# A change to a kernel

A Trainium2 kernel in raw Bass. Each change is traced through the code before it is run; then its result is given, and at the end why.

## The inputs

From the reference program:

~~~python
kernel_name = 'mk_adaln_attn_ffn_d1_seqx_r8_5ad9c4'
~~~

The reference program's inputs, by name, type and shape:

~~~text
x: float32 [128, 32, 256]
cond_2048: float32 [128, 256]
L0_cond_rms_weight: float32 [256]
L0_cond_Wk: float32 [256, 256]
L0_cond_Wo: float32 [256, 256]
L0_cond_ln_gamma: float32 [256]
L0_cond_ln_beta: float32 [256]
L0_attn_W_attn: float32 [256, 768]
L0_attn_b_attn: float32 [768]
L0_attn_W_proj: float32 [256, 256]
L0_attn_b_proj: float32 [256]
L0_cond2_W_ih: float32 [256, 768]
L0_cond2_W_hh: float32 [256, 768]
L0_cond2_b_ih: float32 [768]
L0_cond2_b_hh: float32 [768]
L0_ffn_weight: float32 [256, 256]
L0_ffn_scale_weight: float32 [256]
L0_ffn_bias: float32 [256]
~~~

## The kernel

This version passes the check below. Parts that the changes do not touch are left out, as marked.

~~~python
from contextlib import ExitStack
import numpy as np
import concourse.bass as bass
from concourse import mybir
ALU = mybir.AluOpType
ACT = mybir.ActivationFunctionType
AX_X = mybir.AxisListType.X
F32 = mybir.dt.float32
I32 = mybir.dt.int32
F32R = mybir.dt.float32r
B, S, E = 128, 32, 256
NH, HD = 32, 8
NBLK = 8
P = 128
C = E // P
TB = P // S
GT = 4
GB = GT * TB
NG = B // GB
NT = B // TB
# ... lines 21 to 25 left out
GC = GT * P
GH = 2
TH = GT // GH
# ... lines 29 to 42 left out
def shape_constants():
# ... lines 44 to 46 left out
    fill = np.tile(np.where(causal, 0.0, MASKED - (k - q) * slope), (TB, 1))
    keep = np.tile(causal.astype(np.float32), (TB, 1))
    key = np.tile(np.exp((np.arange(S) - (S - 1)) * slope), P // S)[:, None]
    member = np.zeros((P, MH), np.float32)
    share = np.zeros((P, GC), np.float32)
# ... lines 52 to 58 left out
NCONST = K_SHARE + GC
def adaln_attn_gru_ffn(nc, x_tok, x_feat, cond_t, wkwo, wqkv, wp, wih, whh, wf, vecs, rows, consts, v_dram, out):
    ctx = ExitStack()
    with ctx:
        def sb(name, shape, dt=F32):
            return ctx.enter_context(nc.sbuf_tensor(name, shape, dt))
        def sem(name):
            return ctx.enter_context(nc.semaphore(name))
        xf = sb("xf", [P, C, NG, S, GB])
        yT_r = [sb(f"yT_r{k}", [P, C, GC], F32R) for k in range(2)]
# ... lines 69 to 75 stand in the diff
        blk_pair = sb("blk_pair", [P, C, NBLK, 2, GB])
        ssq = sb("ssq", [P, 1])
        dotq = sb("dotq", [P, 1])
        rinv = sb("rinv", [P, 1])
        cs = sb("cs", [P, 1])
        cT = sb("cT", [1, P])
        cmx = sb("cmx", [1, GB])
        csum = sb("csum", [1, GB])
        ra = sb("ra", [P, MH])
        share_r = sb("share_r", [P, GC], F32R)
        proj_r = sb("proj_r", [P, E], F32R)
        st = sb("st", [P, GT, 6])
        mv = sb("mv", [P, GT, 2])
        rstd = sb("rstd", [P, GT])
        centre = sb("centre", [P, GT])
        minus_half = sb("minus_half", [P, GT])
        minus_one = sb("minus_one", [P, GT])
        carrier = sb("carrier", [P, 3])
# ... lines 94 to 100 stand in the diff
        brz = sb("brz", [P, 4])
        row = sb("row", [P, NROW, E])
        bq = sb("bq", [P, C])
        b_out = sb("b_out", [P, C])
# ... lines 105 to 112 stand in the diff
            kbd = attention_only.enter_context(nc.sbuf_tensor("kbd", [P, C, KH, GC], F32))
            vbd = attention_only.enter_context(nc.sbuf_tensor("vbd", [P, HG + 1, GH, TB, TH * VW], F32))
            qn = attention_only.enter_context(nc.sbuf_tensor("qn", [P, 2, C, GC], F32))
            kn = attention_only.enter_context(nc.sbuf_tensor("kn", [P, C, GC], F32))
# ... lines 117 to 124 stand in the diff
        zg = sb("zg", [P, C, B])
        zc = sb("zc", [P, C, B])
        zh = sb("zh", [P, C, B])
        npre = sb("npre", [P, C, B])
        ng = sb("ng", [P, C, B])
        ost = sb("ost", [P, 2, C, 4 * B])
        x_r = [sb(f"x_r{k}", [P, C, S * B], F32R) for k in range(2)]
        h_r = [sb(f"h_r{k}", [P, 2, C, 4 * B], F32R) for k in range(2)]
        ident = kst[:, K_ID:K_ID + P]
        keep = kst[:, K_KEEP:K_KEEP + S].bitcast(I32)
# ... lines 135 to 137 left out
        ps_s = ctx.enter_context(nc.psum_tensor("ps_s", [P, 1024], F32))
        ps_t = ctx.enter_context(nc.psum_tensor("ps_t", [P, 1024], F32))
        ps_o = ctx.enter_context(nc.psum_tensor("ps_o", [P, 512], F32))
        ps_m = ctx.enter_context(nc.psum_tensor("ps_m", [P, 512], F32))
        ps_a = ctx.enter_context(nc.psum_tensor("ps_a", [P, 1024], F32))
# ... lines 143 to 149 left out
        warm_zeros = sem("warm_zeros")
# ... lines 151 to 191 left out
        bv_mm = sem("bv_mm")
# ... lines 193 to 199 left out
        k_in = [sem("k_in0"), sem("k_in1")]
        v_in = [sem("v_in0"), sem("v_in1")]
        sc_mm = sem("sc_mm")
        sc_out = sem("sc_out")
        sc_max = sem("sc_max")
        sc_sub = [sem("sc_sub_dve"), sem("sc_sub_pool")]
        sc_exp = sem("sc_exp")
        pt_mm = sem("pt_mm")
        pt_out = sem("pt_out")
        pv_mm = sem("pv_mm")
# ... lines 210 to 216 stand in the diff
        g_r = sem("g_r")
        g_z = sem("g_z")
        g_n = sem("g_n")
        n_filled = sem("n_filled")
        s_r = sem("s_r")
        s_z = sem("s_z")
        zc_done = sem("zc_done")
        zh_done = sem("zh_done")
        rh_done = sem("rh_done")
        npre_done = sem("npre_done")
        n_done = sem("n_done")
        nz_done = sem("nz_done")
        h_done = sem("h_done")
        w_hi = sem("w_hi")
        w_lo = sem("w_lo")
        x_hi = sem("x_hi")
        x_lo = sem("x_lo")
        h_hi = sem("h_hi")
        h_lo = sem("h_lo")
        f_mm = sem("f_mm")
        f_out = sem("f_out")
# ... lines 238 to 243 stand in the diff
            return {"r": ps_s, "z": ps_t, "n": ps_a}[which][:, m * 512:(m + 1) * 512]
        def slot_of(which, m, t):
            return (t - FILL_OFFSET[which, m]) % 4
        def gate_part(which, m, t):
            slot = slot_of(which, m, t)
            return gate_bank(which, m)[:, slot * B:(slot + 1) * B]
        def x_pair(x, c, u):
            return x[:, c, 2 * u * B:(2 * u + 2) * B]
        def step_pair(c, u):
            return xf[:, c, :, 2 * u:2 * u + 2, :].rearrange("p g t b -> p t g b")
# ... lines 254 to 259 left out
        def _(sp):
            sp.dma_start(xf[:, :, 0, :, :].rearrange("p c t b -> p c (t b)"), x_feat[0]).then_inc(l_xf0[0], DMA)
# ... lines 262 to 265 left out
            sp.dma_start(xg[:, :, :], x_group(0)).then_inc(l_xg, DMA)
            sp.dma_start(w_qkv[:, :, :], wqkv).then_inc(l_attn, DMA)
            sp.dma_start(xf[:, :, 1, :, :].rearrange("p c t b -> p c (t b)"), x_feat[1]).then_inc(l_xf0[1], DMA)
            sp.dma_start(w_p[:, :, :], wp).then_inc(l_attn, DMA)
            sp.dma_start(xf[:, :, 2, :, :].rearrange("p c t b -> p c (t b)"), x_feat[2]).then_inc(l_xf0[2], DMA)
            for dst, src in ((w_ih, wih), (w_hh, whh), (w_f, wf)):
# ... lines 272 to 278 left out
            def save_v(k, half):
                sp.dma_start(v_dram[bass.ds(k, 1), half, :, :, :].rearrange("o h p n -> p (o h) n"),
                             vn[:, half, :, :]).then_inc(v_saved, DMA)
            def load_v(k, half):
                for h in range(HG):
                    sp.dma_start(vbd[32 * h:32 * h + 32, h, half, :, :],
                                 v_dram[bass.ds(k, 1), half, h, :, :].rearrange("o (b s) n -> s (o b) n", b=TB)
                                 ).then_inc(v_in[half], DMA)
            sp.wait_ge(z_done, 2)
            sp.dma_start(xg[:, :, :], x_group(1)).then_inc(l_xg, DMA)
# ... lines 289 to 297 left out
            def group_loads(g, norm_ahead, cond_ahead):
                if cond_ahead:
                    sp.wait_ge(blk_sum, C * g + 3 * C)
                    sp.dma_start(xf[:, :, bass.ds(g + 3, 1), :, :].rearrange("p c o t b -> p c (o t b)"),
                                 x_feat[bass.ds(g + 3, 1), :, :, :].rearrange("o p c n -> (o p) c n")
                                 ).then_inc(l_xf, DMA)
                if norm_ahead:
                    sp.wait_ge(z_done, 2 * g + 4)
                    sp.dma_start(xg[:, :, :], x_group(g + 2)).then_inc(l_xg, DMA)
# ... lines 307 to 321 left out
            for g in range(NG - 3):
                group_loads(g, True, True)
            group_loads(NG - 3, True, False)
            group_loads(NG - 2, False, False)
# ... lines 326 to 328 left out
            def store_last(half):
                f = QUADS - 1
                cols = slice(2 * half * B, (2 * half + 2) * B)
                sp.wait_ge(f_out, 4 * C * f + 4 * half + 4)
                sp.dma_start(out[f, :, :, cols], ost[:, f % 2, :, cols]).then_inc(stored[f % 2][half], DMA)
            for f in range(QUADS - 1):
                for m in range(C):
                    store(f, m)
            store_last(0)
            store_last(1)
            for q in range(2):
                for m in range(C):
# ... lines 341 to 347 stand in the diff
            nc.gpsimd.memset(proj_r[:, :].bitcast(F32), 0.0).then_inc(proj_zero, 1)
            nc.gpsimd.memset(kbd[:, :, :, :], 0.0).then_inc(zeroed, 1)
            pool.wait_ge(pool_consts, 3)
            def inverse_std(k):
                pool.wait_ge(bn_done, 2 * k + 2)
                pool.wait_ge(y_done, GT * k)
                nc.gpsimd.tensor_tensor(rstd[:, :], mv[:, :, 1], eps_t[:, :], ALU.add).then_inc(eps_added, 1)
                nc.gpsimd.tensor_tensor(centre[:, :], mv[:, :, 0], minus_one[:, :], ALU.mult).then_inc(mean_neg, 1)
                pool.wait_ge(eps_added, k + 1)
                nc.gpsimd.tensor_tensor(rstd[:, :], rstd[:, :], minus_half[:, :], ALU.pow).then_inc(std_done, 1)
# ... lines 358 to 363 left out
            def rest_of_y(k):
                for c in range(C):
                    pool.wait_ge(yt_hi, C * k + c + 1)
                    pool.wait_ge(yt_out, C * k + c + 1)
                    nc.gpsimd.tensor_tensor(yT_r[1][:, c, :], yT[:, c, :], yT_r[0][:, c, :],
                                            ALU.subtract).then_inc(yt_lo, 1)
            def block_sums(k):
                pool.wait_ge(l_xf, DMA * (k - 2))
                pool.wait_ge(kw_mm, k)
                for c in range(C):
                    four = xf[:, c, k, :, :].rearrange("p (n a w) b -> p n a w b", a=2, w=2)
                    nc.gpsimd.tensor_tensor(blk_pair[:, c, :, :, :], four[:, :, :, 0, :], four[:, :, :, 1, :],
                                            ALU.add).then_inc(blk_half, 1)
                for c in range(C):
                    pool.wait_ge(blk_half, C * (k - 3) + c + 1)
                    nc.gpsimd.tensor_tensor(blkT[:, c, :, :].rearrange("p b n -> p n b"), blk_pair[:, c, :, 0, :],
                                            blk_pair[:, c, :, 1, :], ALU.add).then_inc(blk_sum, 1)
# ... lines 381 to 386 left out
            def softmax_shift(n):
                _, kept, shifted, m = halves(n % 2)[1]
                pool.wait_ge(sc_max, 2 * n + 2)
                nc.gpsimd.tensor_tensor(shifted, kept, m.unsqueeze(2).to_broadcast([P, NH // 2, S]),
                                        ALU.subtract).then_inc(sc_sub[1], 1)
            softmax_shift(0)
            for g in range(NG):
                for i in range(GT):
                    n = GT * g + i
                    if i == 0 and g + 1 < NG:
                        rest_of_y(g + 1)
                    if i == 0 and g + 2 < NG:
                        inverse_rms(g + 2)
                    if n + 1 < NT:
                        softmax_shift(n + 1)
                    if i == 1 and g + 3 < NG:
                        block_sums(g + 3)
                    if i == 2 and g + 2 < NG:
                        inverse_std(g + 2)
        @block.scalar
        def _(act):
            def copy_out(dst, src):
                return nc.scalar.activation(dst, src, ACT.Copy)
            def cond_out(k, bank, first=False):
# ... lines 411 to 414 left out
                copy_out(kw_sb[:, :, :].rearrange("p a e -> p (a e)"), bank).then_inc(kw_out, 1)
            def round_proj(k, first=False):
# ... lines 417 to 421 left out
                copy_out(proj_r[0:MH, :], proj_ps).then_inc(proj_hi, 1)
# ... lines 423 to 425 left out
            def normalise_tokens(k, tiles=range(GT)):
# ... lines 427 to 438 left out
            def q_chunk(k, m):
                act.wait_ge(q_mm, C * k + m + 1)
                if m == 0 and k >= 2:
                    act.wait_ge(sc_mm, 2 * GT * (k - 1))
                nc.scalar.activation(qn[:, k % 2, m, :], ps_a[:, m * GC:(m + 1) * GC], ACT.Identity,
                                     bias=bq[:, m:m + 1], scale=SCALE).then_inc(q_out, 1)
            def k_chunk(k, m):
                act.wait_ge(k_mm, C * k + m + 1)
                if m == 0 and k >= 1:
                    for half in range(GH):
# ... lines 449 to 458 left out
            def softmax_exp(n, p):
                for h in range(2):
                    act.wait_ge(sc_sub[h], n + 1)
                    part = sc[:, p, h * 512:(h + 1) * 512]
                    nc.scalar.activation(part, part, ACT.Exp).then_inc(sc_exp, 1)
            def probs_out(n):
                for h in range(2):
                    act.wait_ge(pt_mm, 2 * n + h + 1)
                    act.wait_ge(pv_mm, n)
                    copy_out(pT[:, h * HW:(h + 1) * HW, :].rearrange("p q n -> p (q n)"),
# ... lines 469 to 475 stand in the diff
            cond_exp(0)
            round_proj(0, first=True)
            act.wait_ge(l_attn, 2 * DMA)
# ... lines 479 to 484 stand in the diff
            transpose_out(0)
            act.wait_ge(w_ready, 1)
            q_chunk(0, 0)
            q_chunk(0, 1)
            cond_exp(1)
            k_chunk(0, 0)
            k_chunk(0, 1)
            v_half(0, 0)
            v_half(0, 1)
            round_proj(1)
# ... lines 495 to 497 left out
            def tile_step(g, i):
                n = GT * g + i
                last_group = g + 1 == NG
                if i == 0 and not last_group:
                    transpose_out(g + 1)
                if i == 1 and g + 2 < NG:
# ... lines 504 to 513 left out
                if i == 1 and g + 2 < NG:
                    round_proj(g + 2)
                if i == 2 and not last_group:
                    v_half(g + 1, 0)
                    v_half(g + 1, 1)
                if i == 3 and g + 2 < NG:
                    normalise_tokens(g + 2)
                if n + 1 < NT:
                    softmax_exp(n + 1, (n + 1) % 2)
                if i == 3 and g + 3 < NG:
                    cond_out(g + 3, ps_a[:, 0:512])
# ... lines 525 to 530 stand in the diff
                    else:
                        copy_out(w_f_r[0][:, :, :], w_f[:, :, :]).then_inc(w_hi, 1)
            for g in range(NG):
                for i in range(GT):
                    tile_step(g, i)
            attn_out(NT - 1)
            def gates(t):
                for gate, dst, mm, done, b0 in (("r", rg, g_r, s_r, 0), ("z", zg, g_z, s_z, 2)):
                    act.wait_ge(mm, t + 1)
                    for c in range(C):
                        nc.scalar.activation(dst[:, c, :], gate_part(gate, c, t), ACT.Sigmoid,
                                             bias=brz[:, b0 + c:b0 + c + 1]).then_inc(done, 1)
                for c in range(C):
                    act.wait_ge(npre_done, C * t + c + 1)
                    nc.scalar.activation(ng[:, c, :], npre[:, c, :], ACT.Tanh).then_inc(n_done, 1)
            def round_state(t):
                f, slot = t // 4, t % 4
                if slot == 0 and f >= 2:
                    act.wait_ge(f_mm, 2 * f - 2)
                act.wait_ge(h_done, C * t + C)
                copy_out(h_r[0][:, f % 2, :, slot * B:(slot + 1) * B], hT[:, t % 2, :, :]).then_inc(h_hi, 1)
            def round_input(u):
# ... lines 553 to 559 stand in the diff
            for t in range(S):
                gates(t)
                round_state(t)
                if t % 2 == 0 and t + 6 < S:
                    round_input(t // 2 + 3)
        @block.vector
        def _(dve):
            def block_sums(k, loaded, n, first=False):
                dve.wait_ge(loaded, n)
                if not first:
                    dve.wait_ge(kw_mm, k)
                for c in range(C):
                    src = xf[:, c, bass.ds(k, 1), :, :].rearrange("p o (n w) b -> p (o n) b w", w=S // NBLK)
                    nc.vector.tensor_reduce(blkT[:, c, :, :].rearrange("p b n -> p n b"), src,
                                            axis=AX_X, op=ALU.add).then_inc(blk_sum, 1)
# ... lines 575 to 578 left out
            def cond_sums(k):
                dve.wait_ge(kw_out, k + 1)
                keys = kw_sb[:, 0, :]
                nc.vector.tensor_tensor_reduce(out=junk[:, 0, :], in0=keys, in1=keys, scale=1.0, scalar=0.0,
                                               op0=ALU.mult, op1=ALU.add, accum_out=ssq[:, :]).then_inc(kw_red, 1)
                nc.vector.tensor_tensor_reduce(out=junk[:, 1, :], in0=keys, in1=wqr[:, :], scale=1.0, scalar=0.0,
                                               op0=ALU.mult, op1=ALU.add, accum_out=dotq[:, :]).then_inc(kw_red, 1)
                dve.wait_ge(kw_red, 2 * k + 2)
                nc.vector.tensor_scalar(rinv[:, :], ssq[:, :], 1.0 / E, EPS, ALU.mult, ALU.add).then_inc(c_mean, 1)
# ... lines 588 to 592 left out
            def cond_shift(k):
# ... lines 594 to 596 left out
                nc.vector.tensor_tensor(cTv, row_ps, cmx[:, :].unsqueeze(2).to_broadcast([1, GB, NBLK]),
                                        ALU.subtract).then_inc(c_sub, 1)
            def cond_normalise(k):
                dve.wait_ge(c_exp, k + 1)
                nc.vector.tensor_reduce(csum[:, :], cTv, axis=AX_X, op=ALU.add).then_inc(c_sum, 1)
# ... lines 602 to 610 left out
            def rest_of_proj(k):
                dve.wait_ge(proj_hi, k + 1)
                nc.vector.tensor_tensor(proj_r[LO_ROW:MH, :], proj_ps[LO_ROW:MH, :], proj_r[LO_ROW:MH, :],
                                        ALU.subtract).then_inc(proj_lo, 1)
            def add_proj(k):
                dve.wait_ge(l_xg, DMA * (k + 1))
                for h in range(2):
# ... lines 618 to 620 left out
                    nc.vector.tensor_tensor(y[:, 2 * h:2 * h + 2, :].rearrange("p t e -> p (t e)"),
                                            xg[:, 2 * h:2 * h + 2, :].rearrange("p t e -> p (t e)"),
                                            ps_a[:, h * 512:(h + 1) * 512], ALU.add).then_inc(z_done, 1)
            def token_stats(k):
                for i in range(GT):
                    dve.wait_ge(z_done, 2 * k + i // 2 + 1)
                    last = nc.vector.bn_stats(st[:, i, :], y[:, i, :])
                last.then_inc(bn_done, 1)
            def mean_and_variance(k):
                dve.wait_ge(bn_done, 2 * k + 1)
                nc.vector.memset(carrier[:, 2:3], 0.0)
                for i in range(GT):
                    last = nc.vector.bn_aggr(mv[:, i, :], st[:, i, :])
                last.then_inc(bn_done, 1)
            def rest_of_weights(m):
                cols = slice(m * E, (m + 1) * E)
                dve.wait_ge(wqkv_hi, m + 1)
                nc.vector.tensor_tensor(w_qkv_r[1][:, :, cols], w_qkv[:, :, cols], w_qkv_r[0][:, :, cols],
                                        ALU.subtract).then_inc(wqkv_lo, 1)
# ... lines 640 to 652 left out
            def softmax_shift(n, p):
                _, kept, shifted, m = halves(p)[0]
                dve.wait_ge(sc_max, 2 * n + 1)
                nc.vector.tensor_tensor(shifted, kept, m.unsqueeze(2).to_broadcast([P, NH // 2, S]),
                                        ALU.subtract).then_inc(sc_sub[0], 1)
            def normalise(n):
                dve.wait_ge(pv_mm, n + 1)
                o5 = ps_o[:, 0:NQ * 40].rearrange("p (q s d) -> p q s d", q=NQ, s=HG + 1)
                nc.vector.reciprocal(rden[:, :].rearrange("p (q s) -> p q s", s=HG),
                                     o5[:, :, HG, 0:HG]).then_inc(den_inv, 1)
                dve.wait_ge(den_inv, n + 1)
                nc.vector.tensor_tensor(
# ... lines 665 to 677 stand in the diff
                1).to_broadcast([P, NH, S])).then_inc(filled, 1)
            cond_scores(0)
            cond_shift(0)
            cond_normalise(0)
            select_blocks(0)
            nc.vector.memset(ones, 0.0).then_inc(filled, 1)
            rest_of_proj(0)
            rest_of_weights(0)
            block_sums(1, l_xf0[1], DMA)
            add_proj(0)
            token_stats(0)
            mean_and_variance(0)
# ... lines 690 to 695 stand in the diff
                last = nc.vector.tensor_copy(slot, key_factor[32 * h:32 * h + 32, :].unsqueeze(1).to_broadcast(
                    [32, GT * TB * NQ, 1]))
            last.then_inc(zeroed, 1)
            cond_sums(1)
            cond_scores(1)
            cond_shift(1)
            cond_normalise(1)
            dve.wait_ge(bv_mm, 1)
            nc.vector.tensor_tensor(b_out[:, :], ps_s[:, 0:C], vec[:, V_BPROJ:V_BPROJ + C],
                                    ALU.add).then_inc(b_out_done, 1)
# ... lines 706 to 715 left out
            nc.vector.tensor_tensor(w_f[:, :, :], w_f[:, :, :],
                                    row[:, R_FSC, :].unsqueeze(1).to_broadcast([P, C, E]), ALU.mult).then_inc(w_ready, 1)
            nc.vector.tensor_tensor(brz[:, :], vec[:, V_BIH:V_BIH + 4], vec[:, V_BHH:V_BHH + 4],
                                    ALU.add).then_inc(w_ready, 1)
            def rest_of_gru_weights(i):
                w, w_r = (w_ih[:, i, :], [r[:, i, :] for r in w_ih_r]) if i < C else (
                    w_f[:, :, :], [r[:, :, :] for r in w_f_r])
                dve.wait_ge(w_hi, i + 1)
                nc.vector.tensor_tensor(w_r[1], w, w_r[0], ALU.subtract).then_inc(w_lo, 1)
            def tile_step(g, i):
                n = GT * g + i
                norm_ahead = g + 2 < NG
                if n > 0:
                    normalise(n - 1)
                if norm_ahead and i == 1:
                    cond_shift(g + 2)
                if norm_ahead and i == 2:
                    add_proj(g + 2)
                if n + 1 < NT:
                    softmax_mask(n + 1, (n + 1) % 2)
                if norm_ahead and i == 0:
                    cond_sums(g + 2)
                if norm_ahead and i == 1:
                    cond_normalise(g + 2)
                if norm_ahead and i == 2:
                    token_stats(g + 2)
                if n + 1 < NT:
                    softmax_max(n + 1, (n + 1) % 2)
                if norm_ahead and i == 1:
                    select_blocks(g + 2)
                if n + 1 < NT:
                    softmax_shift(n + 1, (n + 1) % 2)
                if norm_ahead and i == 2:
                    mean_and_variance(g + 2)
                if norm_ahead and i == 0:
                    cond_scores(g + 2)
# ... lines 752 to 765 stand in the diff
                if t == 0:
                    dve.wait_ge(n_filled, C)
                for c in range(C):
                    dve.wait_ge(s_r, C * t + c + 1)
                    nc.vector.scalar_tensor_tensor(rg[:, c, :], ps_o[:, c * B:(c + 1) * B],
                                                   vec[:, V_BHH + 4 + c:V_BHH + 5 + c], rg[:, c, :],
                                                   ALU.add, ALU.mult).then_inc(rh_done, 1)
                for c in range(C):
                    dve.wait_ge(rh_done, C * t + c + 1)
                    nc.vector.scalar_tensor_tensor(npre[:, c, :], gate_part("n", c, t),
                                                   vec[:, V_BIH + 4 + c:V_BIH + 5 + c], rg[:, c, :],
                                                   ALU.add, ALU.add).then_inc(npre_done, 1)
                dve.wait_ge(s_z, C * t + C)
                nc.vector.tensor_scalar(zc[:, :, :], zg[:, :, :], -1.0, 1.0, ALU.mult, ALU.add).then_inc(zc_done, 1)
# ... lines 780 to 785 left out
                for c in range(C):
                    dve.wait_ge(nz_done, C * t + c + 1)
                    nc.vector.tensor_tensor(new[:, c, :], ng[:, c, :], zh[:, c, :], ALU.add).then_inc(h_done, 1)
            def rest_of_state(t):
                f, part = t // 4, slice(t % 4 * B, (t % 4 + 1) * B)
                dve.wait_ge(h_hi, t + 1)
                nc.vector.tensor_tensor(h_r[1][:, f % 2, :, part], hT[:, t % 2, :, :], h_r[0][:, f % 2, :, part],
                                        ALU.subtract).then_inc(h_lo, 1)
            def rest_of_input(u):
                for c in range(C):
                    dve.wait_ge(x_hi, C * u + c + 1)
                    lo, hi = (x_pair(x, c, u).rearrange("p (t g b) -> p t g b", t=2, g=NG)
                              for x in (x_r[1], x_r[0]))
                    nc.vector.tensor_tensor(lo, step_pair(c, u), hi, ALU.subtract).then_inc(x_lo, 1)
            def emit_step(f, m, e, src):
                nc.vector.scalar_tensor_tensor(
                    ost[:, f % 2, m, e * B:(e + 1) * B].rearrange("p (g b) -> p g b", g=NG),
                    src.rearrange("p (g b) -> p g b", g=NG),
                    vec[:, V_FFNB + m:V_FFNB + m + 1], xf[:, m, :, 4 * f + e, :],
                    ALU.add, ALU.add).then_inc(f_out, 1)
            def emit(f, m):
                if f >= 2:
                    dve.wait_ge(stored[f % 2][m], DMA * (f // 2))
                dve.wait_ge(f_mm, C * f + m + 1)
                for e in range(4):
                    emit_step(f, m, e, ps_m[:, e * B:(e + 1) * B])
            def emit_last(half, bank):
                f = QUADS - 1
                dve.wait_ge(f_mm, C * f + half + 1)
                if half == 0:
                    for m in range(C):
                        dve.wait_ge(stored[f % 2][m], DMA * (f // 2))
# ... lines 818 to 824 stand in the diff
                state(t)
                rest_of_state(t)
                f = t // 4 - 1
                if f >= 0 and t % 4 == 1:
                    emit(f, 0)
                if f >= 0 and t % 4 == 2:
                    emit(f, 1)
                if t % 2 == 0 and t + 6 < S:
                    rest_of_input(t // 2 + 3)
            emit_last(0, ps_m)
            emit_last(1, gate_bank("r", 0))
        @block.tensor
        def _(pe):
            def block_product(k, bank, c):
                pe.wait_ge(blk_sum, C * k + C)
                last = nc.tensor.matmul(bank, blkT[:, c, :, :].rearrange("p b n -> p (b n)"), w_kwo[:, c, :],
                                        start=(c == 0), stop=(c == C - 1))
                if c == C - 1:
                    last.then_inc(kw_mm, 1)
# ... lines 844 to 856 left out
            def spread_proj(k):
                pe.wait_ge(proj_lo, k + 1)
                for i in range(GT):
                    last = nc.tensor.matmul(ps_a[:, i * E:(i + 1) * E], share_r[:, i * P:(i + 1) * P],
                                            proj_r[:, :], start=True, stop=True)
                    if i % 2:
                        last.then_inc(r_mm, 1)
            def transpose_y(k, sums_ahead=True):
# ... lines 865 to 867 left out
                for c in range(C):
                    for i in range(GT):
                        pe.wait_ge(y_done, GT * k + i + 1)
                        last = nc.tensor.transpose(ps_a[:, c * 512 + i * P:c * 512 + (i + 1) * P],
                                                   y[:, i, c * P:(c + 1) * P], ident)
                    last.then_inc(yt_mm, 1)
            def project_qk(k, first_col, done, m):
                bank = ps_a[:, m * GC:(m + 1) * GC]
                for a, b in ((0, 0), (1, 0), (0, 1)):
                    if b == 1:
                        pe.wait_ge(yt_lo, C * k + C)
                    for c in range(C):
                        last = nc.tensor.matmul(bank, w_qkv_r[a][:, c, first_col + m * P:first_col + (m + 1) * P],
                                                yT_r[b][:, c, :], start=(a == b == c == 0), stop=(b == 1 and c == C - 1))
                last.then_inc(done, 1)
            def project_v(k, h):
                for i in (2 * h, 2 * h + 1):
                    for c in range(C):
                        for a, b in ((0, 0), (1, 0), (0, 1)):
                            last = nc.tensor.matmul(ps_a[:, i * E:(i + 1) * E], yT_r[a][:, c, i * P:(i + 1) * P],
                                                    w_qkv_r[b][:, c, 2 * E:3 * E], start=(a == b == c == 0),
                                                    stop=(b == 1 and c == C - 1))
                last.then_inc(v_mm, 1)
            def value_bias():
                for m in range(C):
                    for c in range(C):
                        last = nc.tensor.matmul(ps_s[:, m:m + 1], w_p[:, c, m * P:(m + 1) * P],
                                                vec[:, V_BV + c:V_BV + c + 1], start=(c == 0), stop=(c == C - 1))
                last.then_inc(bv_mm, 1)
            def work_ahead(k, i, h):
# ... lines 898 to 901 left out
                elif i == 1:
                    pe.wait_ge(q_out, 2 * k + h + 1)
                    project_qk(k, E, k_mm, h)
                elif i == 2:
                    pe.wait_ge(k_out, 2 * k + h + 1)
                    if 0 < k < NG - 1:
                        pe.wait_ge(z_done, 2 * k + 2 + h + 1)
                    project_v(k, h)
            def scores(n, g, i, first=False):
# ... lines 911 to 914 left out
                for c in range(C):
                    for r in range(RH):
                        rows = slice(r * P // RH, (r + 1) * P // RH)
                        for b in range(TB):
                            cols = slice(i * P + b * S, i * P + (b + 1) * S)
                            out_cols = slice((r * C + c) * KH * S, (r * C + c + 1) * KH * S)
                            last = nc.tensor.matmul(ps_s[b * S:(b + 1) * S, out_cols], qn[rows, g % 2, c, cols],
                                                    kbd[rows, c, :, cols], start=True, stop=True,
                                                    tile_position=(r * P // RH, b * S))
                        if c == C - 1:
                            last.then_inc(sc_mm, 1)
            def transpose_probs(n, p, first=False):
                for h in range(2):
# ... lines 928 to 930 left out
                    for q in range(HW):
                        col = (h * HW + q) * P
                        last = nc.tensor.transpose(ps_t[:, col:col + P], sc[:, p, col:col + P], ident)
                    last.then_inc(pt_mm, 1)
            def probs_v(n, g, i):
                pe.wait_ge(v_in[i // 2], HG * DMA * (g + 1))
                pe.wait_ge(pt_out, 2 * n + 2)
                for q in range(NQ):
                    for b in range(TB):
                        col = i % TH * VW + q * HD
                        last = nc.tensor.matmul(
                            ps_o[32 * b:32 * b + 32, q * 40:(q + 1) * 40], pT[:, q, 32 * b:32 * b + 32],
                            vbd[:, :, i // TH, b, col:col + HD],
                            start=True, stop=True, tile_position=(0, 32 * b))
                last.then_inc(pv_mm, 1)
            def transpose_attn(n):
                pe.wait_ge(o_norm, n + 1)
# ... lines 948 to 964 stand in the diff
            block_products(0, ps_a[:, 0:512])
            keep_warm(5)
            pe.wait_ge(l_small, 3 * DMA)
            cond_row(0)
            keep_warm(4)
            cond_col(0)
            batch_proj(0)
            pe.wait_ge(share_ready, 1)
            spread_proj(0)
            block_products(1, ps_m[:, :])
# ... lines 975 to 991 left out
            scores(0, 0, 0, first=True)
            pe.wait_ge(z_done, 4)
            block_products(2, ps_a[:, 0:512])
            def tile_step(g, i):
                n = GT * g + i
                last_group, norm_ahead = g + 1 == NG, g + 2 < NG
                if i == 0 and not last_group:
                    transpose_y(g + 1, norm_ahead)
                if n + 1 < NT:
                    scores(n + 1, (n + 1) // GT, (n + 1) % GT)
# ... lines 1002 to 1009 stand in the diff
                    work_ahead(g + 1, i, 0)
                    work_ahead(g + 1, i, 1)
                if norm_ahead and i == 0:
                    cond_row(g + 2)
                if g + 3 < NG and i == 3:
                    pe.wait_ge(v_out, 2 * g + 4)
                    block_products(g + 3, ps_a[:, 0:512])
                if norm_ahead and i == 1:
                    pe.wait_ge(k_out, 2 * g + 3)
                    batch_proj(g + 2)
                probs_v(n, g, i)
                if norm_ahead and i == 1:
                    pe.wait_ge(k_out, 2 * g + 4)
                    spread_proj(g + 2)
            for g in range(NG):
# ... lines 1025 to 1031 stand in the diff
                        last = nc.tensor.matmul(dst, w_r[a][:, c, col:col + P], rhs_r[b][:, c, :],
                                                start=first, stop=(c == C - 1 and a == 1), skip_group_check=True)
                        first = False
                return last
            GATE_COL = {"r": 0, "z": E, "n": 2 * E}
            def from_input(gate, m, t, read):
                last = t
                while last + 1 < S and slot_of(gate, m, last + 1) != 0:
                    last += 1
                slots = slice(slot_of(gate, m, t) * B, (slot_of(gate, m, last) + 1) * B)
                pe.wait_ge(x_lo, C * (last // 2 + 1))
                if read is not None:
                    pe.wait_ge(*read)
                return exact_product(gate_bank(gate, m)[:, slots], w_ih_r, GATE_COL[gate] + m * P,
                                     [x[:, :, t * B:(last + 1) * B] for x in x_r])
            def from_state(t, gates):
                old = hT[:, (t + 1) % 2, :, :]
                for which in gates:
                    done = {"r": g_r, None: g_n, "z": g_z}[which]
                    col = {"r": 0, "z": E, None: 2 * E}[which]
                    for c in range(C):
                        for m in range(C):
                            dst = gate_part(which, m, t) if which else ps_o[:, m * B:(m + 1) * B]
                            last = nc.tensor.matmul(dst, w_hh[:, c, col + m * P:col + (m + 1) * P], old[:, c, :],
                                                    start=(which is None and c == 0 and m == 0), stop=(c == C - 1),
                                                    skip_group_check=True)
                    last.then_inc(done, 1)
            def ffn(f, m):
# ... lines 1060 to 1062 left out
                exact_product(ps_m[:, :], w_f_r, m * P, [h[:, f % 2, :, :] for h in h_r]).then_inc(f_mm, 1)
            def ffn_last(half, bank):
                f = QUADS - 1
                cols = slice(2 * half * B, (2 * half + 2) * B)
                pe.wait_ge(h_lo, 4 * f + 2 * half + 2)
                for m in range(C):
                    last = exact_product(bank[:, 2 * m * B:(2 * m + 2) * B], w_f_r, m * P,
                                         [h[:, f % 2, :, cols] for h in h_r], first=(m == 0))
                last.then_inc(f_mm, 1)
            def refill(t):
# ... lines 1073 to 1075 left out
                    from_input("z", 0, t + 1, (s_z, C * t + 1))
                if t % 4 == 0:
                    from_input("r", 1, t + 1, (s_r, C * t + 2))
                    from_input("z", 1, t + 1, (s_z, C * t + 2))
                if t % 4 == 1:
                    if f >= 0:
                        ffn(f, 0)
                    from_input("n", 0, t + 1, (npre_done, C * t + 1))
                if t % 4 == 2:
                    if f >= 0:
                        ffn(f, 1)
# ... lines 1087 to 1093 stand in the diff
            from_state(0, ("r",))
            for m in range(C):
                from_input("n", m, 0, None).then_inc(n_filled, 1)
            for m in (1, 0):
                from_input("z", m, 0, None)
            from_state(0, ("z",))
            refill(0)
            for t in range(1, S):
                pe.wait_ge(h_done, C * t)
                from_state(t, ("r", None, "z"))
                refill(t)
                if t == S - 1:
                    pe.wait_ge(f_out, 4 * C * (QUADS - 1))
                    ffn_last(0, ps_m)
            ffn_last(1, gate_bank("r", 0))
def kernel(x, cond_2048, L0_cond_rms_weight, L0_cond_Wk, L0_cond_Wo, L0_cond_ln_gamma, L0_cond_ln_beta,
# ... lines 1110 to 1118 left out
    def qk_cols(w):
        return w.reshape(-1, RH, C, KH, HD).transpose(0, 2, 1, 4, 3).reshape(-1, E)
    def v_cols(w):
        return w.reshape(-1, NQ, HG, HD).transpose(0, 2, 1, 3).reshape(-1, E)
    def feature(v):
        return v.reshape(-1, P).T
    vecs = np.concatenate([feature(a[n]) for n in (
        "L0_cond_ln_gamma", "L0_cond_ln_beta", "L0_attn_b_proj", "L0_ffn_bias", "L0_cond2_b_ih", "L0_cond2_b_hh")]
        + [feature(qk_cols(ba[0:E])[0]), feature(qk_cols(ba[E:2 * E])[0]), feature(ba[2 * E:])], 1)
    rows = np.stack([cond[1], a["L0_cond_rms_weight"], a["L0_ffn_scale_weight"]])
    ins = {
        "x_tok": x.reshape(B * S // P, P, E),
        "x_feat": x.reshape(NG, GB, S, C, P).transpose(0, 4, 3, 2, 1).reshape(NG, P, C, S * GB),
        "cond_t": chunks(cond.T),
        "wkwo": np.concatenate([chunks(a["L0_cond_Wk"].T), chunks(a["L0_cond_Wo"].T)], 2),
        "wqkv": np.concatenate([chunks(qk_cols(wa[:, 0:E])), chunks(qk_cols(wa[:, E:2 * E])),
                                chunks(v_cols(wa[:, 2 * E:]))], 2),
# ... lines 1136 to 1140 left out
        "rows": np.broadcast_to(rows[None], (P, NROW, E)),
# ... lines 1142 to 1149 left out
    out = nc.dram_tensor("out_feat", (QUADS, P, C, 4 * B), F32, kind="ExternalOutput").ap()
    v_dram = nc.dram_tensor("v_dram", (NG, GH, HG, P, TH * VW), F32, kind="Internal").ap()
# ... lines 1152 to 1154 left out
    return got.reshape(QUADS, P, C, 4, B).transpose(4, 0, 3, 2, 1).reshape(B, S, E)
~~~

## The check

Each version is built for the chip and then run in the instruction-level simulator with its race detector on. The run must end, and the outputs must be finite and agree with the reference within bounds. A version can fail by a data race, a semaphore race, a deadlock, NaN or inf, wrong values, a read of memory that it has not written, or a refusal by the build. The simulator fills memory that was never written with NaN and refuses most reads of bytes that still belong to an earlier tile.

## Change 1, to the kernel above

~~~diff
--- before.py
+++ after.py
@@ -69,7 +69,6 @@
         mx = sb("mx", [P, 2, NH])
         rden = sb("rden", [P, NH])
         on = sb("on", [P, E])
-        oT = sb("oT", [P, C, P])
         kw_sb = sb("kw_sb", [P, 2, E])
         junk = sb("junk", [P, 2, E])
         blkT = sb("blkT", [P, C, GB, NBLK])
@@ -94,7 +93,8 @@
         eps_t = sb("eps_t", [P, GT])
         wqr = sb("wqr", [P, E])
         w_kwo = sb("w_kwo", [P, C, 2 * E])
-        w_p, w_f = (sb(n, [P, C, E]) for n in ("w_p", "w_f"))
+        w_f = sb("w_f", [P, C, E])
+        w_p_r = [sb(f"w_p_r{k}", [P, C, E], F32R) for k in range(2)]
         w_ih = sb("w_ih", [P, C, 3 * E])
         w_hh = sb("w_hh", [P, C, 3 * E])
         vec = sb("vec", [P, NVEC])
@@ -105,8 +105,11 @@
         kst = sb("kst", [P, NCONST])
         hT = sb("hT", [P, 2, C, B])
         w_qkv_r = [sb(f"w_qkv_r{k}", [P, C, 3 * E], F32R) for k in range(2)]
-        with ExitStack() as first_group_only:
-            w_qkv = first_group_only.enter_context(nc.sbuf_tensor("w_qkv", [P, C, 3 * E], F32))
+        with ExitStack() as until_last_norm:
+            w_qkv = until_last_norm.enter_context(nc.sbuf_tensor("w_qkv", [P, C, 3 * E], F32))
+            w_p = until_last_norm.enter_context(nc.sbuf_tensor("w_p", [P, C, E], F32))
+            xg = until_last_norm.enter_context(nc.sbuf_tensor("xg", [P, GT, E], F32))
+            y = until_last_norm.enter_context(nc.sbuf_tensor("y", [P, GT, E], F32))
         w_ih_r = [sb(f"w_ih_r{k}", [P, C, 3 * E], F32R) for k in range(2)]
         w_f_r = [sb(f"w_f_r{k}", [P, C, E], F32R) for k in range(2)]
         with ExitStack() as attention_only:
@@ -117,8 +120,7 @@
             vn = attention_only.enter_context(nc.sbuf_tensor("vn", [P, GH, HG, TH * VW], F32))
             sc = attention_only.enter_context(nc.sbuf_tensor("sc", [P, 2, NH * S], F32))
             pT = attention_only.enter_context(nc.sbuf_tensor("pT", [P, NQ, P], F32))
-            xg = attention_only.enter_context(nc.sbuf_tensor("xg", [P, GT, E], F32))
-            y = attention_only.enter_context(nc.sbuf_tensor("y", [P, GT, E], F32))
+            oT_r = [attention_only.enter_context(nc.sbuf_tensor(f"oT_r{k}", [P, 2, C, 2 * P], F32R)) for k in range(2)]
             yT = attention_only.enter_context(nc.sbuf_tensor("yT", [P, C, GC], F32))
             masked = attention_only.enter_context(nc.sbuf_tensor("masked", [P, NH * S], F32))
         rg = sb("rg", [P, C, B])
@@ -210,7 +212,10 @@
         den_inv = sem("den_inv")
         o_norm = sem("o_norm")
         ot_mm = sem("ot_mm")
-        ot_out = sem("ot_out")
+        ot_hi = sem("ot_hi")
+        ot_lo = sem("ot_lo")
+        wp_hi = sem("wp_hi")
+        wp_lo = sem("wp_lo")
         x1_mm = sem("x1_mm")
         x1_out = sem("x1_out")
         w_ready = sem("w_ready")
@@ -238,6 +243,9 @@
         stored = [[sem(f"stored{q}_{m}") for m in range(C)] for q in range(2)]
         block = ctx.enter_context(nc.Block())
         proj_ps = ps_a[0:MH, 0:E]
+        zeros = oT_r[0][:, 0, 0, :].bitcast(F32)
+        def attn_pair(k, n):
+            return oT_r[k][:, n // 2 % 2, :, n % 2 * P:(n % 2 + 1) * P]
         def x_group(g):
             return x_tok[bass.ds(g * GT, GT), :, :].rearrange("t p e -> p t e")
         def gate_bank(which, m):
@@ -341,7 +349,7 @@
                     sp.wait_ge(stored[q][m], DMA * (QUADS // 2))
         @block.gpsimd
         def _(pool):
-            nc.gpsimd.memset(oT[:, :, :], 0.0).then_inc(warm_zeros, 1)
+            nc.gpsimd.memset(zeros, 0.0).then_inc(warm_zeros, 1)
             nc.gpsimd.memset(minus_half[:, :], -0.5).then_inc(pool_consts, 1)
             nc.gpsimd.memset(minus_one[:, :], -1.0).then_inc(pool_consts, 1)
             nc.gpsimd.memset(eps_t[:, :], EPS).then_inc(pool_consts, 1)
@@ -469,7 +477,9 @@
                              ps_t[:, h * 512:(h + 1) * 512]).then_inc(pt_out, 1)
             def attn_out(n):
                 act.wait_ge(ot_mm, n + 1)
-                copy_out(oT[:, :, :].rearrange("p c n -> p (c n)"), ps_m[:, 0:E]).then_inc(ot_out, 1)
+                if n % 2 == 0 and n >= 4:
+                    act.wait_ge(x1_mm, n - 2)
+                copy_out(attn_pair(0, n), ps_m[:, 0:E].rearrange("p (c n) -> p c n", c=C)).then_inc(ot_hi, 1)
             cond_out(0, ps_a[:, 0:512], first=True)
             act.wait_ge(l_small, 3 * DMA)
             copy_out(share_r[:, :], share).then_inc(share_ready, 1)
@@ -479,6 +489,7 @@
             for m in range(3):
                 cols = slice(m * E, (m + 1) * E)
                 copy_out(w_qkv_r[0][:, :, cols], w_qkv[:, :, cols]).then_inc(wqkv_hi, 1)
+            copy_out(w_p_r[0][:, :, :], w_p[:, :, :]).then_inc(wp_hi, 1)
             cond_out(1, ps_m[:, :])
             normalise_tokens(0)
             act.wait_ge(l_small, 3 * DMA)
@@ -525,6 +536,8 @@
                 if g == NG - 2 and i <= C:
                     if i == 0:
                         act.wait_ge(wqkv_lo, 3)
+                        act.wait_ge(wp_lo, 1)
+                        act.wait_ge(bv_mm, 1)
                         act.wait_ge(w_ready, 2)
                     if i < C:
                         copy_out(w_ih_r[0][:, i, :], w_ih[:, i, :]).then_inc(w_hi, 1)
@@ -553,7 +566,7 @@
                 for c in range(C):
                     copy_out(x_pair(x_r[0], c, u).rearrange("p (t g b) -> p t g b", t=2, g=NG), step_pair(c, u)
                              ).then_inc(x_hi, 1)
-            act.wait_ge(x1_out, C * (B // TB))
+            act.wait_ge(x1_out, B // TB)
             for u in range(3):
                 round_input(u)
             act.wait_ge(w_ready, 3)
@@ -665,13 +678,18 @@
                     on[:, :].rearrange("p (q s d) -> p q s d", q=NQ, s=HG), o5[:, :, 0:HG, :],
                     rden[:, :].rearrange("p (q s) -> p q s", s=HG).unsqueeze(3).to_broadcast([P, NQ, HG, HD]),
                     ALU.mult).then_inc(o_norm, 1)
-            def residual(n, g, i):
-                dve.wait_ge(x1_mm, n + 1)
-                for c in range(C):
-                    xs = xf[:, c, bass.ds(g, 1), :, i * TB:(i + 1) * TB].rearrange("p o t b -> p (o b) t")
-                    nc.vector.scalar_tensor_tensor(
-                        xs, ps_m[:, E + c * P:E + (c + 1) * P].rearrange("p (b t) -> p b t", b=TB),
-                        b_out[:, c:c + 1], xs, ALU.add, ALU.add).then_inc(x1_out, 1)
+            def rest_of_attn(n):
+                dve.wait_ge(ot_hi, n + 1)
+                nc.vector.tensor_tensor(attn_pair(1, n), ps_m[:, 0:E].rearrange("p (c n) -> p c n", c=C),
+                                        attn_pair(0, n), ALU.subtract).then_inc(ot_lo, 1)
+            def residual(j):
+                pair, m = j // 2, j % 2
+                g, b0 = pair // GH, pair % GH * 2 * TB
+                dve.wait_ge(x1_mm, j + 1)
+                xs = xf[:, m, g, :, b0:b0 + 2 * TB].rearrange("p t b -> p b t")
+                nc.vector.scalar_tensor_tensor(
+                    xs, ps_m[:, E:2 * E].rearrange("p (b t) -> p b t", b=2 * TB),
+                    b_out[:, m:m + 1], xs, ALU.add, ALU.add).then_inc(x1_out, 1)
             dve.wait_ge(wq_done, 1)
             cond_sums(0)
             nc.vector.tensor_copy(masked[:, :].rearrange("p (h k) -> p h k", k=S), kst[:, K_FILL:K_FILL + S].unsqueeze(
@@ -690,6 +708,8 @@
             nc.vector.tensor_scalar(bq[:, :], vec[:, V_BQ:V_BQ + C], SCALE, None, ALU.mult).then_inc(w_ready, 1)
             rest_of_weights(1)
             rest_of_weights(2)
+            dve.wait_ge(wp_hi, 1)
+            nc.vector.tensor_tensor(w_p_r[1][:, :, :], w_p[:, :, :], w_p_r[0][:, :, :], ALU.subtract).then_inc(wp_lo, 1)
             dve.wait_ge(filled, 2)
             for h in range(HG):
                 slot = ones[32 * h:32 * h + 32, :, h:h + 1]
@@ -752,14 +772,19 @@
                 if g == NG - 2 and 0 < i:
                     rest_of_gru_weights(i - 1)
                 if n > 0:
-                    residual(n - 1, (n - 1) // GT, (n - 1) % GT)
+                    rest_of_attn(n - 1)
+                if n > 2:
+                    residual(n - 3)
                 if norm_ahead and i == 1:
                     rest_of_proj(g + 2)
             for g in range(NG):
                 for i in range(GT):
                     tile_step(g, i)
             normalise(NT - 1)
-            residual(NT - 1, NG - 1, GT - 1)
+            residual(NT - 3)
+            rest_of_attn(NT - 1)
+            residual(NT - 2)
+            residual(NT - 1)
             def state(t):
                 old, new = hT[:, (t + 1) % 2, :, :], hT[:, t % 2, :, :]
                 dve.wait_ge(g_n, t + 1)
@@ -818,7 +843,7 @@
                 for m in range(C):
                     for e in range(2):
                         emit_step(f, m, 2 * half + e, bank[:, (2 * m + e) * B:(2 * m + e + 1) * B])
-            dve.wait_ge(x1_out, C * (B // TB))
+            dve.wait_ge(x1_out, B // TB)
             for u in range(3):
                 rest_of_input(u)
             for t in range(S):
@@ -948,17 +973,22 @@
                 for c in range(C):
                     last = nc.tensor.transpose(ps_m[:, c * P:(c + 1) * P], on[:, c * P:(c + 1) * P], ident)
                 last.then_inc(ot_mm, 1)
-            def project_out(n):
-                pe.wait_ge(ot_out, n + 1)
-                for m in range(C):
+            def project_out(j):
+                pair, m = j // 2, j % 2
+                pe.wait_ge(ot_lo, 2 * pair + 2)
+                if j == 0:
+                    pe.wait_ge(wp_lo, 1)
+                else:
+                    pe.wait_ge(x1_out, j)
+                for a, b in ((0, 0), (1, 0), (0, 1)):
                     for c in range(C):
-                        last = nc.tensor.matmul(ps_m[:, E + m * P:E + (m + 1) * P], w_p[:, c, m * P:(m + 1) * P],
-                                                oT[:, c, :], start=(c == 0), stop=(c == C - 1))
+                        last = nc.tensor.matmul(ps_m[:, E:2 * E], w_p_r[a][:, c, m * P:(m + 1) * P],
+                                                oT_r[b][:, pair % 2, c, :], start=(a == b == c == 0),
+                                                stop=(b == 1 and c == C - 1))
                 last.then_inc(x1_mm, 1)
             def keep_warm(products):
                 for _ in range(products):
-                    nc.tensor.matmul(ps_t[:, 0:256], oT[:, 0, :], oT[:, :, :].rearrange("p c n -> p (c n)"),
-                                     start=True, stop=True)
+                    nc.tensor.matmul(ps_t[:, 0:256], zeros[:, 0:P], zeros, start=True, stop=True)
             pe.wait_ge(warm_zeros, 1)
             keep_warm(6)
             pe.wait_ge(l_kwo, DMA)
@@ -1002,8 +1032,8 @@
                 if n > 0:
                     transpose_attn(n - 1)
                 transpose_probs(n, n % 2, first=(n == 0))
-                if n > 0:
-                    project_out(n - 1)
+                if n > 2:
+                    project_out(n - 3)
                 if norm_ahead and i == 1:
                     cond_col(g + 2)
                 if i < 3 and not last_group:
@@ -1025,7 +1055,8 @@
                 for i in range(GT):
                     tile_step(g, i)
             transpose_attn(NT - 1)
-            project_out(NT - 1)
+            for j in range(NT - 3, NT):
+                project_out(j)
             def exact_product(dst, w_r, col, rhs_r, first=True):
                 for c in range(C):
                     for a, b in ((0, 0), (0, 1), (1, 0)):
@@ -1087,7 +1118,7 @@
                     from_input("n", 1, t + 1, (npre_done, C * t + 2))
             pe.wait_ge(l_gru, 4 * DMA)
             from_state(0, (None,))
-            pe.wait_ge(x1_out, C * (B // TB))
+            pe.wait_ge(x1_out, B // TB)
             pe.wait_ge(w_lo, C + 1)
             for gate, m in (("r", 1), ("r", 0)):
                 from_input(gate, m, 0, None)
~~~

### Trace

1. Hunks in order.
- SBUF: `oT` is removed.
- `w_p` leaves the permanent area and `w_p_r[0..1]` (F32R) joins it.
- `w_qkv`, `w_p`, `xg` and `y` share one scope under the later `w_ih_r`, `w_f_r`.
- `oT_r[0..1]` [P,2,C,256] replaces `xg`, `y` in `attention_only`.
- Semaphores: `ot_out` becomes `ot_hi`, `ot_lo`; `wp_hi`, `wp_lo` are new.
- `zeros` and `attn_pair` are views; Pool clears `zeros`.
- ACT: `attn_out` writes `oT_r[0]` from `ps_m[:, 0:E]`; `w_p_r[0]` is copied; two more waits precede `w_ih_r`.
- DVE: `rest_of_attn` reads `ps_m[:, 0:E]`; `residual(j)` reads `ps_m[:, E:2*E]`; `w_p_r[1]` is made.
- PE: `project_out(j)` is delayed to tile j+3, three-term, and writes `ps_m[:, E:2*E]`; `keep_warm` uses `zeros`.
- `x1_out` targets become `B // TB`.

2. Constants: TB=4, GB=16, NG=8, NT=32. From `sc_mm` at two increments per tile, RH=2 and KH=8. The widths of `ps_o` give HG=4, NQ=8, and VW=64.

3. Does the overlay fit and stay ordered? `w_qkv` 6144, `w_p` 2048, `xg` 4096, `y` 4096 make 16384 bytes. `w_ih_r` 12288 plus `w_f_r` 4096 is the same 16384. So `w_ih_r[0]` lies on `w_qkv`, `w_ih_r[1]` on `w_p` and `xg`, and `w_f_r` on `y`. ACT's first write, at g=6 i=0, waits `wqkv_lo` 3, `wp_lo` 1 and `bv_mm` 1, which covers the readers of `w_qkv` and `w_p`. `xg` was last read by `add_proj(7)` at DVE tile (5,2), and `token_stats(7)` waits `z_done` 16 before DVE goes on. `y` was last read by `transpose_y(7)`, which signals `yt_mm`; `w_f_r[0]` follows `transpose_out(7)` on ACT, whose body is left out, though it copies that transpose. No fault is shown.

4. Total space. `attention_only`: kbd 32768, vbd 20480, qn 8192, kn 4096, vn 4096, sc 8192, pT 4096, oT_r 8192, yT 4096, masked 4096, together 98304. The later tensors take 6144+8192+65536+16384 = 96256, so 98304 rules. The other visible tensors are:
- xf 32768, yT_r 8192, mx 256, rden 128, on 1024, kw_sb 2048, junk 2048, blkT 1024, blk_pair 2048;
- small statistics and rows about 1000, share_r 2048, proj_r 1024, wqr 1024, w_kwo 4096;
- w_f 2048, w_p_r 4096, w_ih and w_hh 12288, row 3072, hT 2048, w_qkv_r 12288, overlay 16384.

That makes roughly 209,270 bytes without `kst` and `ra`. K_SHARE, on which NCONST rests, and MH are left out; about 3200 bytes for `kst` and `ra` would give about 212,500 against about 208 KiB. Net growth is 1024 bytes. The total cannot be formed exactly, so this stays a risk and not a finding.

5. `zeros` is [P,256] F32. Pool's memset signals `warm_zeros`, which PE awaits; operands are 128 stationary and 256 moving columns. The first overwrite is `attn_out(0)`, behind `ot_mm` 1, which PE raises after its warm products. This closes.

6. Is `w_p_r` complete before use? `project_out(0)` waits `wp_lo` 1, and DVE makes that after `wp_hi`. ACT copies after `l_attn` reaches 2*DMA, the full count of both loads. This closes.

7. Is a pair buffer overwritten too early? Even n=4 writes slot 0, last used by j=0 and 1. `act.wait_ge(x1_mm, 2)` covers both. A middle trip, n=16: `x1_mm` 14 covers j=12, 13, the users of pair 6 in the same slot. The DVE write follows through `ot_hi`. This closes.

8. Values: pair p takes tiles 2p and 2p+1, thus eight batches. `g = pair // GH`, `b0 = pair % GH * 8`, and the product columns run (b,t), as `xs` does. Last: j=31, pair 15, g=7, b0=8, m=1. Every chunk is met once, giving `x1_out` 32 = `B // TB`. Correct.

9. Deadlock? At tile n, DVE `residual(n-3)` needs `x1_mm` n-2 from PE's `project_out(n-3)` of the same tile, which needs `ot_lo` at most n-1, made in DVE tile n-1, and `x1_out` n-3, also from tile n-1. At the tail, `project_out(30)` needs `ot_lo` 32 from `rest_of_attn(31)`, which follows `residual(29)`; that needs only `project_out(29)`. No cycle.

10. The bank `ps_m`: [P,512] F32 is one 2 KiB bank, with both halves in it. Does `transpose_attn(n-1)` wait for earlier readers? It waits `o_norm` n, set by `normalise(n-1)`, after DVE's `rest_of_attn(n-2)` and `residual(n-4)`; the former had waited `ot_hi` n-1. Those reads are closed.

11. Is `project_out(n-3)` ordered against the readers of tile n-1's transposes? At n=3, PE issues `transpose_attn(2)`, raising `ot_mm` to 3. That releases ACT's `attn_out(2)`, reading `ps_m[:, 0:E]`. PE goes on through `transpose_probs(3)` to `project_out(0)`, which waits `ot_lo` 2 and `wp_lo` 1. `ot_lo` 2 is `rest_of_attn(1)`, from DVE tile 2. Nothing in it follows `attn_out(2)`. PE therefore may write `ps_m[:, E:2*E]` during ACT's read, or during DVE's `rest_of_attn(2)` read, in the same bank and the same quadrants.

12. Could another wait close it? The waits inside `transpose_probs` are left out. Its natural inputs, `sc_exp` for tile 3 and the evacuation of tile 2's probabilities, are made in ACT's preceding tile, while `attn_out(2)` cannot start before tile 3's `transpose_attn(2)`. DVE's `rest_of_attn(2)` stands at the end of its tile 3 work, after `softmax_shift`, so an early wait of PE would hardly cover it. Middle trip n=16: j=13 waits `ot_lo` 14 and `x1_out` 13, while `attn_out(15)` raises `ot_hi` to 16; the gap is the same. The old code had `pe.wait_ge(ot_out, n + 1)` for the tile just transposed, which held PE until ACT had read the bank.

13. Do disjoint columns excuse it? The Trainium skill's PSUM page states that a TensorE write and a ScalarE or VectorE read of one bank and quadrant collide even at disjoint columns, and asks for guarding by bank. At the tail, DVE's `residual(29)` and ACT's `attn_out(31)` also read that bank unordered.

14. Ranking: the unordered access of bank `ps_m` recurs from tile 3 in every tile, and is met before any numerical check. The space total is the lesser doubt. Data flow, counts and overlays close. The forecast is a PSUM bank conflict between `project_out(n-3)` and the reads of tile n-1's transposes.

Verdict before the run: it fails with a data race (chance of passing: 23 in 100).

### Result

The version failed with a data race.

~~~text
PsumBankConflict: PSUM bank conflict (core 0): Activation READ(ps_m) and the earlier PE WRITE(ps_m) both use PSUM bank 5, partitions 0-31, and nothing orders them: the earlier instruction is PE instruction #390 and engine Activation is only synchronized with PE instructions through #376.
Prior Instruction I-4284 :  PE Matmult out=[dt.float32@ps_m_set+256:[[512, 128], [1, 256]]] in=[dt.float32r@oT_r1_set+256:[[1024, 128], [1, 256]], dt.float32r@w_p_r0_set+256:[[512, 128], [1, 128]]] start_tensor_calc=False stop_tensor_calc=True tile_size=(128, 128) tile_position=(0, 0)  update:S[x1_mm]++1
Current Instruction I-778 : ACT Activation wait:S[ot_mm]>=3 out=[dt.float32r@oT_r0_set+512:[[1024, 128], [256, 2], [1, 128]]] in=[dt.float32@ps_m_set:[[512, 128], [1, 256]], 0, 1, 0] func=ActivationFunctionType.Copy  update:S[ot_hi]++1
~~~

## Trying a fix

Step 11 found this. PE #390 is the last product of `project_out(0)`, reading `oT_r1` and `w_p_r0` and writing from `ps_m` column 256. The Activation, waiting `ot_mm` >= 3, is `attn_out(2)`, reading columns 0 to 255. Both touch bank 5; its PE synchronisation reaches only #376.

~~~diff
--- before.py
+++ after.py
@@ -772,8 +772,8 @@
                 if g == NG - 2 and 0 < i:
                     rest_of_gru_weights(i - 1)
+                if n > 2:
+                    residual(n - 3)
                 if n > 0:
                     rest_of_attn(n - 1)
-                if n > 2:
-                    residual(n - 3)
                 if norm_ahead and i == 1:
                     rest_of_proj(g + 2)
@@ -976,4 +976,5 @@
             def project_out(j):
                 pair, m = j // 2, j % 2
+                pe.wait_ge(ot_hi, min(j + 3, NT))
                 pe.wait_ge(ot_lo, 2 * pair + 2)
                 if j == 0:
~~~

PE now waits for ACT's newest read, and `residual(n - 3)`, through `x1_mm`, puts both DVE reads after that product. The tail already has this order, and `min` caps its count at 32. Waiting for `ot_lo` n instead would risk a cycle through `select_blocks` and `cond_col`. The old `ot_out` wait stood at the same place, so deadlock is unlikely. The SBUF total, the hidden waits and the longer value check remain as risks. Chance of passing: 84 in 100.

The patched version passed the check.

The run confirms the order in the loop and, with `min(j + 3, NT)`, at the tail; the patched version was not run on a chip. The patch cures the fault and keeps the three-term product and its lag. It gives up the overlap of `project_out(n - 3)` with the newest copy, and of `rest_of_attn(n - 1)` with that product. Neither hunk was tested alone. The forecast's cycle through `select_blocks` and `cond_col` rests on left-out waits and was not run.

## Why change 1 failed

The deciding rule is the Trainium skill's PSUM page: a TensorE write and a ScalarE or VectorE access in one bank and quadrant collide even at disjoint columns, raise `PSUM_COLLISION` and mostly spoil the read. In the kernel before the change, `pe.wait_ge(ot_out, n + 1)` held PE until the tile just transposed had been copied out. A run on a chip would meet the fault whenever the two overlap in time.

The trace in hindsight. Step 11 decided it, and step 13 supplied the disjoint-column rule. Step 12's "the gap is the same" also holds. At n=16, j=13 awaits `ot_lo` 14, but its `x1_out` 13 comes from `residual(12)`, which follows `rest_of_attn(14)` in DVE tile 15, so there only the reads of the newest transposed tile are open.

Step 12 also rested on left-out waits inside `transpose_probs`; the message settles that none orders this pair. The space doubt of step 4 is settled: the program was built and ran.

The tail fault of step 13, `residual(29)` beside `attn_out(31)`, was not reached in the failing run. The patched version lacks it: `project_out(29)` waits `ot_hi` 32, and `residual(29)` waits `x1_mm` 30, which that product raises.

To carry over. When a matmul is delayed past a transpose into the other half of its PSUM bank, check that each reader of the newest transpose on the same quadrants is ordered either before the matmul or after it; waits for the matmul's own operands need not do this.
